# A change to a kernel

A Trainium2 kernel in raw Bass. Each change is traced through the code before it is run; then its result is given, and at the end why.

## The inputs

From the reference program:

~~~python
kernel_name = 'mk_recurrent_d1_jaxref_r8_0e30f8'
~~~

The reference program's inputs, by name, type and shape:

~~~text
L0_attn_x: float32 [4, 512, 256]
L0_attn_Wq: float32 [256, 128]
L0_attn_Wk: float32 [256, 128]
L0_attn_Wkg1: float32 [256, 16]
L0_attn_Wkg2: float32 [16, 128]
L0_attn_bkg2: float32 [128]
L0_attn_Wv: float32 [256, 256]
L0_attn_Wg: float32 [256, 256]
L0_attn_bg: float32 [256]
L0_attn_Wo: float32 [256, 256]
L0_attn_ln1_w: float32 [256]
L0_attn_ln2_w: float32 [256]
L0_attn_W1: float32 [256, 704]
L0_attn_W3: float32 [256, 704]
L0_attn_W2: float32 [704, 256]
L0_ffn_router_w: float32 [16, 256]
L0_ffn_expert_bias: float32 [16]
L0_ffn_gate_proj: float32 [16, 256, 224]
L0_ffn_up_proj: float32 [16, 256, 224]
L0_ffn_down_proj: float32 [16, 224, 256]
~~~

## The kernel

This version passes the check below. Parts that the changes do not touch are left out, as marked.

~~~python
from contextlib import ExitStack
import concourse.bass as bass
from concourse import mybir
F32 = mybir.dt.float32
F32R = mybir.dt.float32r
F16 = mybir.dt.float16
I32 = mybir.dt.int32
U32 = mybir.dt.uint32
ALU = mybir.AluOpType
ACT = mybir.ActivationFunctionType
AX = mybir.AxisListType
P = 128
# ... lines 13 to 28 left out
def build_block(nc, x, Wq, Wk, Wkg1, Wkg2, bkg2, Wv, Wg, bg, Wo, ln1_w, ln2_w, W1, W3, W2,
                router_w, expert_bias, gate_proj, up_proj, down_proj, out):
    B, L, D = x.shape
    T = B * L
    NT = T // P
    TPB = L // P
    KC = D // P
    E, _, I = gate_proj.shape
    F = W1.shape[1]
    QK = Wq.shape[1]
    R = Wkg1.shape[1]
    H = 16
    KD = QK // H
    HD = D // H
    DH = HD // KC
# ... lines 44 to 56 left out
    QC, KCOL, ZC, VC, GC = 0, QK, 2 * QK, 3 * QK, 3 * QK + D
    WA = 3 * QK + 2 * D
    FT = [(c * P, min(P, F - c * P)) for c in range((F + P - 1) // P)]
    NF = len(FT)
    FULL = F // P * P
# ... lines 62 to 69 left out
    with ExitStack() as ctx:
# ... lines 71 to 91 left out
        ln1 = sb("ln1", [P, KC], F32)
        ln2 = sb("ln2", [P, KC], F32)
        bz = sb("bz", [P, 1], F32)
        bgT = sb("bgT", [P, KC], F32)
        eb = sb("eb", [P, E], F32)
        bst = sb("bst", [P, NT, 6], F32)
        mv = sb("mv", [P, NT, 2], F32)
        bz_neg = sb("bz_neg", [P, 1], F32)
# ... lines 100 to 120 left out
        w_a = sb("w_a", [P, 2, KC, WA], F16, pre)
        rw = sb("rw", [P, 2, KC, E], F16, pre)
        pre1 = ExitStack()
        wa_raw = sb("wa_raw", [P, KC, WA], F32, pre1)
        wk2 = sb("wk2", [R, QK], F32, pre1)
        wk1 = sb("wk1", [P, KC, R], F32, pre1)
        wk1T = sb("wk1T", [R, KC, P], F32, pre1)
# ... lines 128 to 170 left out
        sq = sb("sq", [P, TPB, D], F32, att)
# ... lines 172 to 176 left out
        on = sb("on", [P, TPB, D], F32, att)
        an2 = sb("an2", [P, TPB, D], F32, att)
        ghead = [sb(f"ghead{i}", [P, TPB * H], F32, att) for i in range(3)]
        grow = [sb(f"grow{i}", [P, TPB], F32, att) for i in range(4)]
# ... lines 181 to 186 left out
        sb("fill2", [P, KC * T + KC * D - UN * ROW], F32)
        xT = sb("xT", [P, 2, 2, KC, P], F16)
        y = sb("y", [P, UN, D], F32)
# ... lines 190 to 192 left out
        xback_f = sb("xback", [P, NT, D], F32)
        wd = sb("wd", [HK, E, IC, D], F32)
        sum_f = w_gu_f[:, :, :].rearrange("p e n -> p (e n)")
        turn_ps = ctx.enter_context(nc.psum_tensor("turn_ps", [P, 2, 512], F32))
        mm_ps = ctx.enter_context(nc.psum_tensor("mm_ps", [P, 4, 512], F32))
        sum_ps = ctx.enter_context(nc.psum_tensor("sum_ps", [P, 2, 512], F32))
        PS = T0, T1 = [turn_ps[:, i, :] for i in range(2)]
        M = [mm_ps[:, i, :] for i in range(4)]
        O0, O1 = [sum_ps[:, i, :] for i in range(2)]
# ... lines 202 to 208 stand in the diff
            scatter zero_row bz_neg wv_mean wv_ready dve_max vt_ready vt_out0 vt_out1 prep_done vr_in0 vr_in1
            k_bank a_bank kv_ready st_ready qs_ready gla_used oT_evac pool_turn act_turn tpo_ready sq_ready
            head_dve on_ready tpb_ready gs_ready og_ready wo_ready xb_ready ms_ready
            row_dve row_rstd an2_ready tpn_ready an2hi_ready an2lo_ready gu_ready sg_ready hf_ready w2_ready xc_ready y_zero ew_ready ewh_ready wd_in xt_ready xh_ready xe_ready eg_ready sl_ready
# ... lines 213 to 218 left out
        vt_out = [s["vt_out0"], s["vt_out1"]]
# ... lines 220 to 223 left out
        def rsqrt_newton_neg(step, r, neg_half_v, t):
            for n in range(NEWTON):
                step(nc.vector.tensor_tensor(t, r, r, ALU.mult))
                step(nc.vector.tensor_tensor(t, t, neg_half_v, ALU.mult))
                ins = nc.vector.scalar_tensor_tensor(out=r, in0=t, scalar=1.5, in1=r, op0=ALU.add, op1=ALU.mult)
                if n < NEWTON - 1:
# ... lines 230 to 254 stand in the diff
            return p + 1 if i == G0_OUT and p < B - 1 else None
        def triple(pe, out_ap, pairs):
            for n, (lhsT, rhs) in enumerate(pairs):
                last = nc.tensor.matmul(out_ap, lhsT, rhs, start=(n == 0), stop=(n == len(pairs) - 1))
            return last
        U = HD // 2
        SCATTER_FROM = 2
        TOK = lambda b: bass.ds(b * L, L)
        TILES = lambda b, i=0, n=TPB: bass.ds(b * TPB + i, n)
        pair_bc = lambda ap: ap.rearrange("p (a l) -> p a l", a=1).to_broadcast((P, 2, L))
        QUARTER = P // 4
        PER = QUARTER // H
        def value_dim(u, j):
            n = 2 * u + j
            return n // DH * DH + n % 4 * PER + n % DH // 4
# ... lines 270 to 272 left out
        def turns(eng, step_fn):
            batch = lambda i: i if 0 <= i < B else None
            for it in range(1, B + 2):
                for u in range(U):
                    step_fn(batch(it), batch(it - 1), batch(it - 2), u)
        head4 = lambda ap: ap.rearrange("p (t h) -> p t h", t=TPB)
        def attention_over(eng):
            eng.wait_ge(s["xc_ready"], 2 * B + 2)
        GROUPS = SLOT_TILES // UN
        def expert(eng, t):
            return eng.value_load(tile_expert[0:1, bass.ds(t, 1)], min_val=0, max_val=E - 1)
        PIECES = NT // 2
        TPP = NT // PIECES
        ysum = [sum_f[:, c * TPP * D:(c + 1) * TPP * D] for c in range(PIECES)]
        ysum2 = [sum_f[:, (PIECES + c) * TPP * D:(PIECES + c + 1) * TPP * D] for c in range(PIECES)]
        xback = [xback_f[:, c * TPP:(c + 1) * TPP, :].rearrange("p t d -> p (t d)") for c in range(PIECES)]
        def experts_at(c, u):
            if not isinstance(c, int):
                return ()
            e = (c - B + 2) * U + u - 1
            return (E - 2, E - 1) if e == E - 2 else (e,) if e >= 0 else ()
        block = ctx.enter_context(nc.Block())
        @block.sync
        def _(sp):
# ... lines 297 to 308 stand in the diff
                sp.dma_start(w13_raw[:, :, 2 * FULL + i * REST:2 * FULL + (i + 1) * REST],
                             w_rows[:, :, FULL:F]).then_inc(s["w13_in"], 16)
            for c in range(KC):
                sp.dma_start(wo[:, c, :], bass.AP(tensor=Wo.tensor, offset=Wo.offset + c * DH * D,
                                                      ap=[[D, DH], [HD * D, H], [1, D]])).then_inc(s["wo_in"], 16)
            nfull = F // P
            sp.dma_start(w2[:, 0:nfull, :], W2[0:nfull * P].rearrange("(c p) n -> p c n", p=P)).then_inc(s["w2_in"], 16)
            sp.dma_start(w2[HP[-1], nfull, :], W2[nfull * P:F]).then_inc(s["w2_in"], 16)
            sp.sem_inc(vt_out[0], 16)
            sp.sem_inc(vt_out[1], 16)
            def store_values(b, c):
                sp.wait_ge(s["vt_ready"], b * 2 + (c + 1))
# ... lines 321 to 329 stand in the diff
                    src = v_dram[bass.ds(b, 1), value_dim(u, j)].rearrange("b h l -> (b h) l")
                    sp.dma_start(vrep[:, u % 2, j, :], bass.AP(tensor=src.tensor, offset=src.offset,
                                                               ap=[[0, KD], [L, H], [1, L]])).then_inc(vr_in[u % 2], 16)
            for c in range(2):
# ... lines 334 to 336 left out
            for u in range(U):
                load_values((u + 2) // U, (u + 2) % U)
                for p, i in outs_at(u):
                    if i in (V0_OUT, V1_OUT):
                        store_values(p, i - V0_OUT)
            for b in range(1, B):
                for u in range(2 if b == 1 else 0, U):
                    load_values(b, u)
            sp.wait_ge(s["gla_used"], U * B + 2)
            sp.wait_ge(s["y_zero"], 16 * U)
            def load_gate_up(e):
                for i, w in enumerate((gate_proj, up_proj)):
                    sp.dma_start(gu_raw[:, e + 1, :, i * I:(i + 1) * I],
# ... lines 350 to 352 left out
            def load_down(e0, e1):
                sp.dma_start(wd[:, e0:e1, :, :].rearrange("p e i d -> p (e i) d"),
                             down_proj[e0:e1].rearrange("e (i p) d -> p (e i) d", p=HK)).then_inc(s["wd_in"], 16)
            def load_rows(g, u):
                sp.dma_start(X[:, u, :], rows_dram[bass.ds((g * UN + u) * P, P), :]).then_inc(x_in[u], 16)
            sp.wait_ge(s["tpn_ready"], KC * B)
            sp.wait_ge(s["scatter"], 16 * (NT * TOP + NPAD))
# ... lines 360 to 362 left out
            sp.wait_ge(s["gu_ready"], 2 * NF * B)
            load_down(E - 2, E)
            attention_over(sp)
            sp.dma_start(xback_f[:, :, :], xr).then_inc(s["xr_in"], 16)
            with sp.Fori(1, GROUPS) as g:
                for u in range(UN):
                    sp.wait_ge(s["y_slots"], g * UN + (u + 3))
                    load_rows(g, u)
            for i in range(2):
                sp.wait_ge(y_out[i], 16 * SLOT_TILES // 2)
            sp.wait_ge(s["eg_ready"], SLOT_TILES + 2)
            for c in range(PIECES):
                for i, dst in enumerate((ysum, ysum2)):
                    sp.dma_start(dst[c].rearrange("p (t d) -> p t d", t=TPP),
                                 y_dram[i].rearrange("(t p) d -> p t d", p=P)[:, c * TPP:(c + 1) * TPP, :])\
                        .then_inc(x_in[c], 16)
            for c in range(PIECES):
                sp.wait_ge(s["out_ready"], c + 1)
                sp.dma_start(outr[:, c * TPP:(c + 1) * TPP, :], ysum[c].rearrange("p (t d) -> p t d", t=TPP))\
                    .then_inc(s["out_done"], 16)
            sp.wait_ge(s["out_done"], 16 * PIECES)
        @block.gpsimd
        def _(pool):
# ... lines 386 to 398 left out
            step(nc.gpsimd.iota(head_i[:, :], pattern=[[-1, H]], base=H, channel_multiplier=1))
# ... lines 400 to 407 left out
            nc.gpsimd.iota(tile_no[:, :], pattern=[[1, SLOT_TILES]], base=0, channel_multiplier=0,
                           allow_small_or_imprecise_dtypes=True).then_inc(s["const_pool"], 1)
            def normed_rows(t):
                nc.gpsimd.tensor_scalar(rows[:, t, 0:D], xn[:, t, :], rsq[:, 1, t:t + 1], shift[:, 1, t:t + 1], ALU.mult,
                                        ALU.add).then_inc(s["an_ready"], 1)
            def decay_sum(p):
                pool.wait_ge(s["z_ready"], p + 1)
                nc.gpsimd.tensor_tensor(zr[:, :], zr[:, :], ze[:, :], ALU.add).then_inc(s["zs_ready"], 1)
            pool.wait_ge(s["ln_ready"], 1)
            for t in range(TPB):
# ... lines 418 to 424 stand in the diff
                pool.wait_ge(s["gla_used"], a * U + (u + 1))
                pool.sem_inc(s["pool_turn"], 1)
                nc.gpsimd.tensor_tensor(qs[:, u % 2, :, :], st[:, u % 2, :, :], pair_bc(q_sb[:, TOK(a)]),
                                        ALU.mult).then_inc(s["qs_ready"], 1)
            def mlp_weights(c, part):
                raw = w13_raw[:, c, :]
                if part == 0:
                    step(nc.gpsimd.tensor_scalar(raw, raw, ln2[:, c:c + 1], 1.0, ALU.mult, ALU.mult))
                if part == 1:
                    step(nc.gpsimd.tensor_scalar(w13[:, 0, c, :], raw, 1.0, 1.0, ALU.mult, ALU.mult))
                if part == 2:
                    step(nc.gpsimd.tensor_tensor(w13[:, 1, c, :], raw, w13[:, 0, c, :], ALU.subtract))
# ... lines 437 to 450 stand in the diff
            def scatter(n):
                for _, (t, j) in zip(range(n), scatters):
                    nc.gpsimd.indirect_dma_start(
                        rows_dram, bass.IndirectOffsetOnAxis(ap=slot_u[:, j, t:t + 1], axis=0),
                        rows[:, t, :], None).then_inc(s["scatter"], 16)
            def scatter_pads(n):
                for _, i in zip(range(n), pads):
                    nc.gpsimd.indirect_dma_start(
                        rows_dram, bass.IndirectOffsetOnAxis(ap=pad_u[:, i:i + 1], axis=0),
                        zrow[:, :], None).then_inc(s["scatter"], 16)
            def step_fn(a, b, c, u):
                if a is not None:
                    if u == 0:
                        pool.wait_ge(s["evac_act"], len(ACT_NTH) * a + ACT_NTH[Q_OUT])
# ... lines 465 to 471 left out
                if b == B - 1 and u < U // 2:
# ... lines 473 to 475 left out
            pool.wait_ge(s["pool_turn"], U * B)
# ... lines 477 to 479 left out
            def add_out(g, u):
# ... lines 481 to 483 left out
                nc.gpsimd.indirect_dma_start(
                    y_dram[u % 2], bass.IndirectOffsetOnAxis(ap=X[:, u, TOKEN_C:TOKEN_C + 1].bitcast(U32), axis=0),
# ... lines 486 to 492 left out
            for c in range(PIECES):
                pool.wait_ge(s["fin_mul"], c + 1)
                nc.gpsimd.tensor_tensor(ysum[c], ysum[c], xback[c], ALU.add).then_inc(s["out_ready"], 1)
# ... lines 496 to 526 stand in the diff
                              zrow[:, 0:w].rearrange("p (a c) -> p a c", a=1).to_broadcast((P, n, w))).then_inc(s[sem_], 16)
            def high_rows(p):
                for c in range(KC):
                    act.wait_ge(s["tp_ready"], p * KC + (c + 1))
                    if p >= 2:
                        act.wait_ge(s["proj_ready"], (p - 1) * OUTS)
                    nc.scalar.activation(anT[:, p % 2, 0, c, :], PS[c], ACT.Copy).then_inc(s["anhi_ready"], 1)
            def decay(p):
                act.wait_ge(s["zs_ready"], p + 1)
# ... lines 536 to 542 stand in the diff
                act.wait_ge(s["proj_ready"], p * OUTS + (i + 1))
                if i == Z_OUT:
                    nc.scalar.activation(zr[:, :], bank_of(p, i), ACT.Relu, scale=-1.0, bias=bz_neg[:, 0:1])
                    nc.scalar.activation(ze[:, :], bank_of(p, i), ACT.Abs, bias=bz[:, 0:1]).then_inc(s["evac_act"], 1)
                    act.wait_ge(s["evac_act"], len(ACT_NTH) * p + 1)
                    nc.scalar.activation(ze[:, :], ze[:, :], ACT.Exp, scale=-1.0).then_inc(s["act_chain"], 1)
                    act.wait_ge(s["act_chain"], p + 1)
                    nc.scalar.activation(ze[:, :], ze[:, :], ACT.Ln, bias=1.0).then_inc(s["z_ready"], 1)
                if i == K_OUT and p == 0:
                    nc.scalar.activation(K_BANK, bank_of(p, i), ACT.Copy).then_inc(s["evac_act"], 1)
                    act.sem_inc(s["k_bank"], 1)
                if i == K_OUT and p > 0:
                    nc.scalar.activation(k_sb[:, TOK(p)], bank_of(p, i), ACT.Copy).then_inc(s["evac_act"], 1)
                if i == Q_OUT:
                    nc.scalar.activation(q_sb[:, TOK(p)], bank_of(p, i), ACT.Copy).then_inc(s["evac_act"], 1)
                if i in (G0_OUT, G1_OUT):
                    c = i - G0_OUT
                    nc.scalar.activation(g_sb[:, c, TOK(p)], bank_of(p, i), ACT.Identity,
                                         bias=bgT[:, c:c + 1]).then_inc(s["evac_act"], 1)
            def fill_bank(bank, src, a, ready):
                nc.scalar.activation(bank, src[:, TOK(a)], ACT.Copy).then_inc(s[ready], 1)
            def value_half(a, half):
                act.wait_ge(s["gla_used"], a * U + (2 + (8 if half else 4)))
                wait(act, s["tpo_ready"], a * 2)
                nc.scalar.activation(oT[:, half, :], O0, ACT.Copy).then_inc(s["oT_evac"], 1)
# ... lines 568 to 574 stand in the diff
            for u in range(U):
                for p, i in outs_at(u):
                    if turned_before(p, i):
                        high_rows(turned_before(p, i))
                    take_out(p, i)
                for t in (2 * u, 2 * u + 1):
                    act.wait_ge(s["an_ready"], t + 1)
                    nc.scalar.activation(xn[:, t, :], xn[:, t, :], ACT.Identity, scale=rsq[:, 0, t:t + 1],
# ... lines 583 to 590 left out
            act.wait_ge(s["evac_act"], len(ACT_NTH) * B)
            act.wait_ge(s["a_ready"], B - 1)
# ... lines 593 to 600 left out
            def rows_high(g, u):
# ... lines 602 to 604 left out
                nc.scalar.activation(xT[:, u % 2, 0, :, :].rearrange("p c n -> p (c n)"), PS[u % 2][:, 0:KC * P],
                                     ACT.Copy).then_inc(s["xh_ready"], 1)
            def gate_silu(c, m):
                act.wait_ge(s["gu_ready"], c * 2 * NF + (2 * m + 1))
                act.wait_ge(s["hf_ready"], c * NF + (m + 1))
                nc.scalar.activation(sg[HP[m], m % 2, :], M[2 * m % NBANK][0:FT[m][1], :], ACT.Silu).then_inc(s["sg_ready"], 1)
            def step_fn(a, b, c, u):
# ... lines 612 to 616 left out
                if b is not None:
                    if u == 0:
                        wait(act, s["on_ready"], b * 2)
                        for i in range(2):
                            act.wait_ge(s["tpo_ready"], b * 2 + (i + 1))
                            nc.scalar.activation(
                                sq[:, 2 * i:2 * i + 2, :].rearrange("p t (h d) -> p t d h", d=HD),
                                PS[i].rearrange("p (t d h) -> p t d h", t=2, d=HD), ACT.Square).then_inc(s["sq_ready"], 1)
# ... lines 625 to 635 left out
                    if u == 7:
# ... lines 637 to 639 left out
                        for t in range(TPB):
                            nc.scalar.activation(an2[:, t, :], xn[:, TILES(b, t, 1), :].rearrange("p a d -> p (a d)"), ACT.Copy,
                                                 scale=grow[1][:, t:t + 1]).then_inc(s["an2_ready"], 1)
                if a is not None and u == U - 1 and a + 1 < B:
                    next_banks(a)
                if b is not None and u == 7:
                    for i in range(KC):
# ... lines 647 to 649 left out
                        nc.scalar.activation(an2T[:, 0, i, :], PS[i], ACT.Copy).then_inc(s["an2hi_ready"], 1)
# ... lines 651 to 655 left out
                for e in experts_at(c, u):
                    act.wait_ge(raw_in[e // 2], 64)
                    wait(act, s["ew_ready"], e)
                    nc.scalar.activation(w_gu[:, e, 0, :, :], gu_raw[:, e + 1, :, :], ACT.Copy).then_inc(s["ewh_ready"], 1)
            turns(act, step_fn)
            act.wait_ge(s["act_turn"], 4 * B)
# ... lines 662 to 670 left out
            def tile_rest(g, u):
# ... lines 672 to 674 left out
                nc.scalar.activation(hT[:, u % 2, :, :], M[2 + u % 2][0:HK, 0:IC * P].rearrange("p (i n) -> p i n", i=IC),
                                     ACT.Copy).then_inc(s["he_ready"], 1)
            def tile_out(g, u):
# ... lines 678 to 682 left out
                nc.scalar.activation(y[:, u, :], sum_ps[:, u % 2, 0:D], ACT.Copy, scale=X[:, u, bass.ds(e + WEIGHT_C, 1)])\
# ... lines 684 to 708 left out
        def _(dve):
            step = sem_chain(dve, s["dve_chain"], 0)
            mean, var = mv[:, :, 0], mv[:, :, 1]
            def statistics(c):
                dve.wait_ge(xq[c], 16)
                for t in range(c * TPB, (c + 1) * TPB):
                    nc.vector.bn_stats(bst[:, t, :], xn[:, t, :]).then_inc(s["stats"], 1)
            def scales(t0, t1, stats):
                ts = slice(t0, t1)
                dve.wait_ge(s["stats"], stats)
                for t in range(t0, t1):
                    nc.vector.bn_aggr(mv[:, t, :], bst[:, t, :]).then_inc(s["stats"], 1)
                dve.wait_ge(s["stats"], stats + (t1 - t0))
                nc.vector.tensor_scalar(nhalf[:, 0, ts], var[:, ts], -0.5, -0.5 * EPS, ALU.mult, ALU.add)\
                    .then_inc(s["ln_chain"], 1)
                step(nc.vector.tensor_scalar(nhalf[:, 1, ts], var[:, ts], -0.5 * (1.0 + EPS), -0.5 * EPS * EPS, ALU.mult, ALU.add))
                step(rsqrt_seed(step, rsq[:, :, ts], nhalf[:, :, ts], NEG_HALF_MAGIC))
                step(rsqrt_newton_neg(step, rsq[:, :, ts], nhalf[:, :, ts], rsq_t[:, :, ts]))
                step(nc.vector.scalar_tensor_tensor(
# ... lines 728 to 740 stand in the diff
            nc.vector.tensor_scalar(wv_mean[:, :, :], wv_mean[:, :, :], -1.0 / HD, None, ALU.mult).then_inc(s["wv_mean"], 1)
# ... lines 742 to 768 stand in the diff
                    nc.vector.tensor_tensor(anT[:, p % 2, 1, c, :], PS[c], anT[:, p % 2, 0, c, :],
                                            ALU.subtract).then_inc(s["anlo_ready"], 1)
            def take_out(p, i):
                if i not in DVE_NTH:
                    return
                dve.wait_ge(s["proj_ready"], p * OUTS + (i + 1))
                if i == LG_OUT:
                    ts = slice(p * TPB, (p + 1) * TPB)
                    nc.vector.tensor_tensor(lg[:, ts, :], bank_of(p, i)[:, 0:TPB * E].rearrange("p (t e) -> p t e", e=E),
                                            rows[:, ts, SCALE_C:SCALE_C + 1].to_broadcast((P, TPB, E)),
                                            ALU.mult).then_inc(s["evac_dve"], 1)
                if i in (V0_OUT, V1_OUT):
                    c = i - V0_OUT
                    dve.wait_ge(vt_out[c], 16 * (p + 1))
# ... lines 783 to 797 stand in the diff
            def recurrence(a, u):
                r = u % 2
                dve.wait_ge(vr_in[r], a * 16 * U + 32 * (u // 2 + 1))
                dve.wait_ge(s["st_ready"], a * 2 * U + (2 * u + 2))
# ... lines 802 to 805 left out
                yield
# ... lines 807 to 810 left out
                for j in range(2):
                    nc.vector.tensor_tensor_scan(st[:, r, j, :], A_BANK, kv[:, r, j, :], 0.0,
                                                 ALU.mult, ALU.add).then_inc(s["st_ready"], 1)
                    if j == 0:
                        yield
            FIRST = 6
# ... lines 817 to 822 stand in the diff
                    take_out(p, i)
            def recurrences_beside_routing():
                for a, u in ((0, FIRST), (0, FIRST + 1), (1, 0), (1, 1)):
                    yield from recurrence(a, u)
                    yield
            beside = recurrences_beside_routing()
            step = sem_chain(dve, s["dve_chain"], step(None), between=lambda: next(beside, None))
            dve.wait_ge(s["proj_ready"], OUTS * B)
            dve.wait_ge(s["evac_dve"], len(DVE_NTH) * B)
            step(nc.vector.tensor_tensor(lg[:, :, :], lg[:, :, :],
                                         eb[:, :].rearrange("p (a e) -> p a e", a=1).to_broadcast((P, NT, E)), ALU.add))
# ... lines 834 to 837 left out
            un = lambda ap: ap.rearrange("p (t a) -> p t a", a=1).to_broadcast((P, NT, E))
            flat = lambda ap: ap.rearrange("p t e -> p (t e)")
            nc.vector.tensor_tensor(prod[:, :, :], lg[:, :, :], un(mx[:, :]), ALU.subtract).then_inc(s["ex_in"], 1)
            v4 = m8[:, :, TOP - 1:TOP].to_broadcast((P, NT, E))
# ... lines 842 to 857 left out
            CUM = M[0][:, 0:NT * E].rearrange("p (t e) -> p t e", e=E)
            TOT = M[0][:, NT * E:2 * NT * E].rearrange("p (t e) -> p e t", e=E)
# ... lines 860 to 862 left out
            step(nc.vector.tensor_tensor(over[:, :, :], inc[:, :, NT - 1:NT].to_broadcast((P, E, NT)),
# ... lines 864 to 866 left out
            step(nc.vector.tensor_tensor(base[:, :], ntc[:, :], ntl[:, :], ALU.subtract))
# ... lines 868 to 904 left out
            for c in range(2):
                dve.wait_ge(vt_out[c], 16 * (B + 1))
            dve.sem_inc(s["hf_ready"], 2)
            dve.sem_inc(s["xc_ready"], 2)
            def split_low(c, u):
                for e in experts_at(c, u - 1):
                    dve.wait_ge(s["ewh_ready"], e + 1)
                    nc.vector.tensor_tensor(w_gu[:, e, 1, :, :], gu_raw[:, e + 1, :, :], w_gu[:, e, 0, :, :],
                                            ALU.subtract).then_inc(s["ew_ready"], 1)
            dve.sem_inc(s["xe_ready"], 2)
            def rows_out(g, u):
                dve.wait_ge(s["xh_ready"], g * UN + (u + 3))
                nc.vector.tensor_tensor(xT[:, u % 2, 1, :, :].rearrange("p c n -> p (c n)"), PS[u % 2][:, 0:KC * P],
                                        xT[:, u % 2, 0, :, :].rearrange("p c n -> p (c n)"), ALU.subtract).then_inc(s["xe_ready"], 1)
# ... lines 919 to 927 left out
            def add_mlp(c):
                for i in range(2):
                    dve.wait_ge(s["w2_ready"], c * 2 + (i + 3))
                    xt = xn[:, TILES(c, 2 * i, 2), :].rearrange("p t d -> p (t d)")
                    nc.vector.tensor_tensor(xt, M[(2 * NF - 1 + i) % NBANK], xt, ALU.add).then_inc(s["xc_ready"], 1)
            def step_fn(a, b, c, u):
# ... lines 934 to 945 left out
                if b is not None:
# ... lines 947 to 954 left out
                    if u == 3:
                        for i in range(2):
                            nc.vector.tensor_tensor(
# ... lines 958 to 960 left out
                                .to_broadcast((P, 2, HD, H)), ALU.mult).then_inc(s["on_ready"], 1)
# ... lines 962 to 973 left out
                    if u == 7:
                        for i in range(KC):
                            dve.wait_ge(s["an2hi_ready"], b * KC + (i + 1))
                            nc.vector.tensor_tensor(an2T[:, 1, i, :], PS[i], an2T[:, 0, i, :],
                                                    ALU.subtract).then_inc(s["an2lo_ready"], 1)
# ... lines 979 to 997 left out
            def hidden(g, u):
                dve.wait_ge(s["sl_ready"], g * UN + (u + 1))
                dve.wait_ge(s["ht_ready"], g * UN + (u + 1))
                nc.vector.scalar_tensor_tensor(out=h[:, u % 2, :], in0=M[u % 2][:, I:2 * I], scalar=X[:, u, SCALE_C:SCALE_C + 1],
# ... lines 1002 to 1023 left out
        def _(pe):
            pe.wait_ge(s["const_pool"], 1)
            pe.wait_ge(s["wz_in"], 48)
            for c in range(KC):
                last = nc.tensor.transpose(WK1p[:, c, :], wk1[:, c, :], ident[:, :])
            last.then_inc(s["wk1_t"], 1)
            for c in range(KC):
                last = nc.tensor.transpose(RWp[:, c, :], rw_raw[:, c * P:(c + 1) * P], ident[0:E, 0:E])
            last.then_inc(s["rw_t"], 1)
            pe.wait_ge(s["wk1_copied"], 1)
            for c in range(KC):
                last = nc.tensor.matmul(Zp[:, c, :], wk1T[:, c, :], wk2[:, :], start=True, stop=True)
# ... lines 1036 to 1038 left out
            def turn_rows(p):
                wait(pe, s["anlo_ready"], p * KC)
                for t in range(TPB):
                    pe.wait_ge(s["an_ready"], p * TPB + (t + 1))
                    for c in range(KC):
                        last = nc.tensor.transpose(PS[c][:, t * P:(t + 1) * P], rows[:, p * TPB + t, c * P:(c + 1) * P], ident[:, :])
                        if t == TPB - 1:
                            last.then_inc(s["tp_ready"], 1)
# ... lines 1047 to 1052 stand in the diff
                if q >= 0 and before in DVE_NTH:
                    pe.wait_ge(s["evac_dve"], len(DVE_NTH) * q + DVE_NTH[before])
                if i == LG_OUT:
                    for t in range(TPB):
                        last = triple(pe, bank_of(p, i)[:, t * E:(t + 1) * E],
                                      [(anT[:, p % 2, hl, c, t * P:(t + 1) * P], rw[:, wl, c, :])
                                       for c in range(KC) for hl, wl in ((0, 0), (0, 1), (1, 0))])
                else:
                    col = COLS[i]
                    last = triple(pe, bank_of(p, i),
                                  [(w_a[:, wl, c, col:col + P], anT[:, p % 2, hl, c, :])
                                   for c in range(KC) for hl, wl in ((0, 0), (0, 1), (1, 0))])
                last.then_inc(s["proj_ready"], 1)
            def read_out(a, u):
# ... lines 1067 to 1069 left out
                for j in range(2):
                    dd = value_dim(u, j) % DH
                    rows_at, off = dd // PER * QUARTER, P - H - dd % PER * H
                    last = nc.tensor.matmul(O0[rows_at:rows_at + QUARTER, :], sumk[:, off:off + QUARTER], qs[:, u % 2, j, :],
# ... lines 1074 to 1080 stand in the diff
            pe.wait_ge(s["const_dve"], 1)
            for u in range(U):
                for p, i in outs_at(u):
                    if turned_before(p, i):
                        turn_rows(turned_before(p, i))
                    project(p, i)
                if u == U - 1:
                    pe.wait_ge(s["m16_ready"], 1)
                    pe.wait_ge(s["evac_act"], len(ACT_NTH) * B)
                    sel = M16[:, :, :].rearrange("p t e -> p (t e)")
                    nc.tensor.matmul(M[0][:, 0:NT * E], before16[:, :], sel, start=True, stop=True)
                    nc.tensor.matmul(M[0][:, NT * E:2 * NT * E], ones16[:, :], sel, start=True, stop=True).then_inc(s["cum_ready"], 1)
# ... lines 1093 to 1101 left out
            def w2_products(c, u):
                if isinstance(c, int) and c == B - 1 and u == 6:
                    pe.wait_ge(s["an2lo_ready"], KC * B)
# ... lines 1105 to 1107 left out
                for t in (2 * (u - NF), 2 * (u - NF) + 1):
                    last = triple(pe, M[(2 * NF - 1 + u - NF) % NBANK][:, (t % 2) * D:(t % 2 + 1) * D],
                                  [(h_mlp[HP[m], m, t * P:(t + 1) * P], w2[HP[m], m, :]) for m in range(NF)])
                last.then_inc(s["w2_ready"], 1)
            def gate_up_mlp(c, m):
# ... lines 1113 to 1119 left out
                for i in range(1 if last else 2):
# ... lines 1121 to 1124 left out
                    col = 2 * FULL if last else i * FULL + m * P
                    triple(pe, M[(2 * m + i) % NBANK],
# ... lines 1127 to 1240 left out
~~~

## The check

Each version is built for the chip and then run in the instruction-level simulator with its race detector on. The run must end, and the outputs must be finite and agree with the reference within bounds. A version can fail by a data race, a semaphore race, a deadlock, NaN or inf, wrong values, a read of memory that it has not written, or a refusal by the build. The simulator fills memory that was never written with NaN and refuses most reads of bytes that still belong to an earlier tile.

## Change 1, to the kernel above

~~~diff
--- before.py
+++ after.py
@@ -202,7 +202,7 @@
         K_BANK, A_BANK = M[3], O1
         NBANK = 3
         s = {n: sem(n) for n in """
-            const_pool const_dve x_in0 x_in1 x_in2 x_in3 wa_in wz_in small_in stats ln_chain ln_ready
+            const_pool const_dve x_in0 x_in1 x_in2 x_in3 wqk_in wv_in wg_in wz_in ln1_in bz_in bg_in late_in stats ln_chain ln_ready
             an_ready anhi_ready anlo_ready xn_ready wk1_t wk1_copied wz_ready rw_t wprep_act wprep_dve w13_in
             wo_in w2_in tp_ready proj_ready evac_act evac_dve z_ready zs_ready
             a_ready dve_chain pool_chain act_chain exp_ready m16_ready cum_ready route_ready pads_ready ex_in
@@ -230,25 +230,28 @@
                     step(ins)
             return ins
         xq = [s[f"x_in{c}"] for c in range(B)]
-        NSMALL = 2 + 1 + KC + 1
-        NWPREP = 4 * KC + KC + 1
-        WK1p = M[1][0:R, 0:KC * P].rearrange("p (c n) -> p c n", c=KC)
-        RWp = M[2][:, 0:KC * E].rearrange("p (c n) -> p c n", c=KC)
-        Zp = M[0][:, 0:KC * QK].rearrange("p (c n) -> p c n", c=KC)
+        WK1p = O0[0:R, 0:KC * P].rearrange("p (c n) -> p c n", c=KC)
+        RWp = O0[:, KC * P:KC * P + KC * E].rearrange("p (c n) -> p c n", c=KC)
+        Zp = M[3][:, 0:KC * QK].rearrange("p (c n) -> p c n", c=KC)
         def hk_view(ap, from_hk):
             return ap.rearrange("p (h k) -> p k h", k=KD) if from_hk else ap.rearrange("p (k h) -> p k h", k=KD)
-        def wparts(c, part):
-            yield (w_a[:, part, c, QC:QC + 2 * QK].rearrange("p (w k h) -> p w k h", w=2, k=KD),
-                   wa_raw[:, c, QC:QC + 2 * QK].rearrange("p (w h k) -> p w k h", w=2, k=KD))
-            yield (w_a[:, part, c, VC:VC + 2 * D].rearrange("p (w d h) -> p w d h", w=2, d=HD),
-                   wa_raw[:, c, VC:VC + 2 * D].rearrange("p (w h d) -> p w d h", w=2, d=HD))
-        Z_OUT, K_OUT, V0_OUT, V1_OUT, LG_OUT, Q_OUT, G0_OUT, G1_OUT = range(8)
+        def qk_view(ap):
+            return ap.rearrange("p (w k h) -> p w k h", w=2, k=KD)
+        def qk_raw(c):
+            return wa_raw[:, c, QC:QC + 2 * QK].rearrange("p (w h k) -> p w k h", w=2, k=KD)
+        def dh_view(c, part, col):
+            return w_a[:, part, c, col:col + D].rearrange("p (d h) -> p d h", d=HD)
+        def dh_raw(c, col):
+            return wa_raw[:, c, col:col + D].rearrange("p (h d) -> p d h", d=HD)
+        V0_OUT, V1_OUT, Z_OUT, K_OUT, LG_OUT, Q_OUT, G0_OUT, G1_OUT = range(8)
+        LOW_PARTS = {V0_OUT: 2 * KC, V1_OUT: 2 * KC, Z_OUT: 3 * KC, K_OUT: 3 * KC, LG_OUT: 3 * KC + 1, Q_OUT: 4 * KC + 1,
+                     G0_OUT: 5 * KC + 1, G1_OUT: 5 * KC + 1}
         OUTS = 8
         COLS = {Z_OUT: ZC, K_OUT: KCOL, V0_OUT: VC, V1_OUT: VC + P, Q_OUT: QC, G0_OUT: GC, G1_OUT: GC + P}
         ACT_NTH = {Z_OUT: 1, K_OUT: 2, Q_OUT: 3, G0_OUT: 4, G1_OUT: 5}
         DVE_NTH = {V0_OUT: 1, V1_OUT: 2, LG_OUT: 3}
         bank_of = lambda p, i: M[(p * OUTS + i) % NBANK]
-        STEP_ENDS = [7, 11, 14, 17, 20, 24, 24, 24]
+        STEP_ENDS = [5, 9, 13, 17, 21, 24, 24, 24]
         def outs_at(u):
             return [(1 + m // OUTS, m % OUTS) for m in range(STEP_ENDS[u - 1] if u else 0, STEP_ENDS[u])]
         def turned_before(p, i):
@@ -297,12 +300,22 @@
             def load_x(c):
                 sp.dma_start(xn[:, c * TPB:(c + 1) * TPB, :], xr[:, c * TPB:(c + 1) * TPB, :]).then_inc(xq[c], 16)
             load_x(0)
-            for w, col in ((Wv, VC), (Wg, GC)):
-                sp.dma_start(wa_raw[:, :, col:col + D], w.rearrange("(c p) n -> p c n", p=P)).then_inc(s["wa_in"], 16)
+            sp.dma_start(wa_raw[:, :, VC:VC + D], Wv.rearrange("(c p) n -> p c n", p=P)).then_inc(s["wv_in"], 16)
             for w, col in ((Wq, QC), (Wk, KCOL)):
-                sp.dma_start(wa_raw[:, :, col:col + QK], w.rearrange("(c p) n -> p c n", p=P)).then_inc(s["wa_in"], 16)
-            for c in range(1, B):
+                sp.dma_start(wa_raw[:, :, col:col + QK], w.rearrange("(c p) n -> p c n", p=P)).then_inc(s["wqk_in"], 16)
+            sp.dma_start(wa_raw[:, :, GC:GC + D], Wg.rearrange("(c p) n -> p c n", p=P)).then_inc(s["wg_in"], 16)
+            load_x(1)
+            def strided(w, offset, ap):
+                return bass.AP(tensor=w.tensor, offset=w.offset + offset, ap=ap)
+            with nc.allow_non_contiguous_dma(reason="a few hundred numbers"):
+                sp.dma_start(bz[:, :], strided(bkg2, 0, [[1, KD], [KD, H], [1, 1]])).then_inc(s["bz_in"], 16)
+                for c in range(KC):
+                    sp.dma_start(bgT[:, c:c + 1], strided(bg, c * DH, [[1, DH], [HD, H], [1, 1]])).then_inc(s["bg_in"], 16)
+            for c in range(2, B):
                 load_x(c)
+            with nc.allow_non_contiguous_dma(reason="a few hundred numbers"):
+                sp.dma_start(ln2[:, :], ln2_w.rearrange("(c p) -> p c", p=P)).then_inc(s["late_in"], 16)
+                sp.dma_start(eb[:, :], expert_bias.rearrange("(a e) -> a e", a=1).to_broadcast((P, E))).then_inc(s["late_in"], 16)
             for i, w in enumerate((W1, W3)):
                 w_rows = w.rearrange("(c p) n -> p c n", p=P)
                 sp.dma_start(w13_raw[:, :, i * FULL:(i + 1) * FULL], w_rows[:, :, 0:FULL]).then_inc(s["w13_in"], 16)
@@ -321,9 +334,8 @@
                 sp.dma_start(v_dram[bass.ds(b, 1), c * DH:(c + 1) * DH].rearrange("b d h l -> (b d h) l"),
                              vt[:, c, :]).then_inc(vt_out[c], 16)
             def load_values(b, u):
-                if u == 0:
-                    for c in range(2):
-                        sp.wait_ge(vt_out[c], 16 * (b + 2))
+                if u % 4 == 0:
+                    sp.wait_ge(vt_out[u // 4], 16 * (b + 2))
                 if b > 0 or u >= 2:
                     sp.wait_ge(s["kv_ready"], b * U + (u + 1))
                 for j in range(2):
@@ -418,7 +430,7 @@
                 normed_rows(t)
             decay_sum(0)
             pool.wait_ge(s["ln_ready"], 2)
-            for t in range(TPB, NT):
+            for t in range(TPB, 2 * TPB):
                 normed_rows(t)
             def product(a, u):
                 pool.wait_ge(s["st_ready"], a * 2 * U + (2 * u + 6))
@@ -437,14 +449,19 @@
             pool.sem_inc(s["qs_ready"], 2)
             pool.wait_ge(s["evac_act"], ACT_NTH[Q_OUT])
             pool.wait_ge(s["w13_in"], 64)
-            pool.wait_ge(s["small_in"], 16 * NSMALL)
+            pool.wait_ge(s["late_in"], 32)
             for u in range(U):
                 for p, i in outs_at(u):
                     if i == Z_OUT:
                         decay_sum(p)
                 product(0, u)
-                if 1 <= u <= 3 * KC:
-                    mlp_weights((u - 1) // 3, (u - 1) % 3)
+                if u == 0:
+                    pool.wait_ge(s["ln_ready"], 3)
+                if u < 2:
+                    for t in range((u + 2) * TPB, (u + 3) * TPB):
+                        normed_rows(t)
+                else:
+                    mlp_weights((u - 2) // 3, (u - 2) % 3)
             pool.sem_inc(s["prep_done"], 1)
             scatters = iter([(t, j) for t in range(NT) for j in range(TOP)])
             pads = iter(range(NPAD))
@@ -496,31 +513,33 @@
         @block.scalar
         def _(act):
             chain = sem_chain(act, s["act_chain"], 0)
+            with nc.allow_non_contiguous_dma(reason="a few hundred numbers"):
+                act.dma_start(ln1[:, :], ln1_w.rearrange("(c p) -> p c", p=P)).then_inc(s["ln1_in"], 16)
             act.dma_start(wk1[:, :, :], Wkg1.rearrange("(c p) n -> p c n", p=P)).then_inc(s["wz_in"], 16)
             act.dma_start(wk2[:, :], Wkg2).then_inc(s["wz_in"], 16)
             act.dma_start(rw_raw[:, :], router_w).then_inc(s["wz_in"], 16)
-            with nc.allow_non_contiguous_dma(reason="a few hundred numbers"):
-                act.dma_start(ln1[:, :], ln1_w.rearrange("(c p) -> p c", p=P)).then_inc(s["small_in"], 16)
-                act.dma_start(ln2[:, :], ln2_w.rearrange("(c p) -> p c", p=P)).then_inc(s["small_in"], 16)
-                def strided(w, offset, ap):
-                    return bass.AP(tensor=w.tensor, offset=w.offset + offset, ap=ap)
-                act.dma_start(bz[:, :], strided(bkg2, 0, [[1, KD], [KD, H], [1, 1]])).then_inc(s["small_in"], 16)
-                for c in range(KC):
-                    act.dma_start(bgT[:, c:c + 1], strided(bg, c * DH, [[1, DH], [HD, H], [1, 1]])).then_inc(s["small_in"], 16)
-                act.dma_start(eb[:, :], expert_bias.rearrange("(a e) -> a e", a=1).to_broadcast((P, E))).then_inc(s["small_in"], 16)
             nc.scalar.preload_act_table_set("natural_log_exp_and_others")
-            act.wait_ge(s["wa_in"], 64)
-            act.wait_ge(s["small_in"], 16 * NSMALL)
-            act.wait_ge(s["wv_ready"], 1)
+            act.wait_ge(s["ln1_in"], 16)
+            act.wait_ge(s["wqk_in"], 32)
             for c in range(KC):
-                for out_ap, in_ap in wparts(c, 0):
-                    nc.scalar.activation(out_ap, in_ap, ACT.Copy, scale=ln1[:, c:c + 1]).then_inc(s["wprep_act"], 1)
+                nc.scalar.activation(qk_view(w_a[:, 0, c, QC:QC + 2 * QK]), qk_raw(c), ACT.Copy,
+                                     scale=ln1[:, c:c + 1]).then_inc(s["wprep_act"], 1)
             act.wait_ge(s["wz_ready"], 1)
             for c in range(KC):
                 nc.scalar.activation(hk_view(w_a[:, 0, c, ZC:ZC + QK], False), hk_view(Zp[:, c, :], True), ACT.Copy,
                                      scale=ln1[:, c:c + 1]).then_inc(s["wprep_act"], 1)
-            act.wait_ge(s["rw_t"], 1)
-            nc.scalar.activation(rw[:, 0, :, :], RWp, ACT.Copy).then_inc(s["wprep_act"], 1)
+            act.wait_ge(s["wv_ready"], 1)
+            for c in range(KC):
+                nc.scalar.activation(dh_view(c, 0, VC), dh_raw(c, VC), ACT.Copy,
+                                     scale=ln1[:, c:c + 1]).then_inc(s["wprep_act"], 1)
+            def router_high():
+                act.wait_ge(s["rw_t"], 1)
+                nc.scalar.activation(rw[:, 0, :, :], RWp, ACT.Copy).then_inc(s["wprep_act"], 1)
+            def gate_weights():
+                act.wait_ge(s["wg_in"], 16)
+                for c in range(KC):
+                    nc.scalar.activation(dh_view(c, 0, GC), dh_raw(c, GC), ACT.Copy,
+                                         scale=ln1[:, c:c + 1]).then_inc(s["wprep_act"], 1)
             def zero(rows, sem_):
                 n, w = rows.shape[0] // P, rows.shape[1]
                 act.dma_start(rows.rearrange("(n p) c -> p n c", p=P),
@@ -536,7 +555,7 @@
                 nc.scalar.activation(A_BANK if p == 0 else a_sb[:, TOK(p)], zr[:, :], ACT.Exp,
                                      scale=-1.0 / NORMALIZER).then_inc(s["a_bank"] if p == 0 else s["a_ready"], 1)
             def take_out(p, i):
-                if i == V1_OUT:
+                if i == LG_OUT:
                     decay(p)
                 if i not in ACT_NTH:
                     return
@@ -568,7 +587,10 @@
             act.sem_inc(s["oT_evac"], 2)
             act.wait_ge(s["zero_row"], 1)
             high_rows(0)
+            router_high()
+            gate_weights()
             act.wait_ge(s["bz_neg"], 1)
+            act.wait_ge(s["bg_in"], 16 * KC)
             for i in range(OUTS):
                 take_out(0, i)
             high_rows(1)
@@ -728,13 +750,17 @@
                     out=shift[:, :, ts], in0=rsq[:, :, ts], scalar=-1.0,
                     in1=mv[:, ts, 0:1].rearrange("p t a -> p a t").to_broadcast((P, 2, t1 - t0)), op0=ALU.mult, op1=ALU.mult))
                 dve.sem_inc(s["ln_ready"], 1)
+            def row_scales(t0, t1):
+                ts = slice(t0, t1)
                 step(nc.vector.tensor_tensor(ctmp[:, ts], rsq[:, 0, ts], rsq[:, 1, ts], ALU.mult))
                 step(nc.vector.scalar_tensor_tensor(
                     out=rows[:, ts, SCALE_C:SCALE_C + 1].rearrange("p t a -> p (t a)"), in0=ctmp[:, ts], scalar=-2.0,
                     in1=nhalf[:, 1, ts], op0=ALU.mult, op1=ALU.mult))
             statistics(0)
             scales(0, TPB, TPB)
-            dve.wait_ge(s["wa_in"], 64)
+            dve.wait_ge(s["wk1_t"], 1)
+            nc.vector.tensor_copy(wk1T[:, :, :], WK1p).then_inc(s["wk1_copied"], 1)
+            dve.wait_ge(s["wv_in"], 16)
             wv = wa_raw[:, :, VC:VC + D].rearrange("p c (h d) -> p c h d", d=HD)
             nc.vector.tensor_reduce(wv_mean[:, :, :], wv, AX.X, ALU.add).then_inc(s["wv_mean"], 1)
             dve.wait_ge(s["wv_mean"], 1)
@@ -742,27 +768,28 @@
             dve.wait_ge(s["wv_mean"], 2)
             nc.vector.tensor_tensor(wv, wv, wv_mean[:, :, :].rearrange("p c (h a) -> p c h a", a=1)
                                     .to_broadcast((P, KC, H, HD)), ALU.add).then_inc(s["wv_ready"], 1)
-            dve.wait_ge(s["wk1_t"], 1)
-            nc.vector.tensor_copy(wk1T[:, :, :], WK1p).then_inc(s["wk1_copied"], 1)
-            dve.wait_ge(s["small_in"], 16 * NSMALL)
-            nc.vector.tensor_scalar(bz_neg[:, :], bz[:, :], -1.0, None, ALU.mult).then_inc(s["bz_neg"], 1)
-            dve.wait_ge(s["wv_ready"], 1)
-            n = 0
-            for c in range(KC):
-                for (lo_ap, in_ap), (hi_ap, _) in zip(wparts(c, 1), wparts(c, 0)):
-                    n += 1
-                    dve.wait_ge(s["wprep_act"], n)
-                    for w in range(2):
-                        nc.vector.scalar_tensor_tensor(out=lo_ap[:, w], in0=in_ap[:, w], scalar=ln1[:, c:c + 1], in1=hi_ap[:, w],
-                                                       op0=ALU.mult, op1=ALU.subtract).then_inc(s["wprep_dve"], 1)
-            n += KC
-            dve.wait_ge(s["wprep_act"], n)
-            for c in range(KC):
-                nc.vector.scalar_tensor_tensor(out=hk_view(w_a[:, 1, c, ZC:ZC + QK], False), in0=hk_view(Zp[:, c, :], True),
-                                               scalar=ln1[:, c:c + 1], in1=hk_view(w_a[:, 0, c, ZC:ZC + QK], False),
-                                               op0=ALU.mult, op1=ALU.subtract).then_inc(s["wprep_dve"], 1)
-            dve.wait_ge(s["wprep_act"], n + 1)
-            nc.vector.tensor_tensor(rw[:, 1, :, :], RWp, rw[:, 0, :, :], ALU.subtract).then_inc(s["wprep_dve"], 1)
+            dve.wait_ge(s["ln1_in"], 16)
+            def qk_low(w):
+                for c in range(KC):
+                    dve.wait_ge(s["wprep_act"], c + 1)
+                    nc.vector.scalar_tensor_tensor(out=qk_view(w_a[:, 1, c, QC:QC + 2 * QK])[:, w], in0=qk_raw(c)[:, w],
+                                                   scalar=ln1[:, c:c + 1], in1=qk_view(w_a[:, 0, c, QC:QC + 2 * QK])[:, w],
+                                                   op0=ALU.mult, op1=ALU.subtract).then_inc(s["wprep_dve"], 1)
+            def dh_low(col, before):
+                for c in range(KC):
+                    dve.wait_ge(s["wprep_act"], before + c + 1)
+                    nc.vector.scalar_tensor_tensor(out=dh_view(c, 1, col), in0=dh_raw(c, col), scalar=ln1[:, c:c + 1],
+                                                   in1=dh_view(c, 0, col),
+                                                   op0=ALU.mult, op1=ALU.subtract).then_inc(s["wprep_dve"], 1)
+            def decay_low():
+                dve.wait_ge(s["wprep_act"], 2 * KC)
+                for c in range(KC):
+                    nc.vector.scalar_tensor_tensor(out=hk_view(w_a[:, 1, c, ZC:ZC + QK], False), in0=hk_view(Zp[:, c, :], True),
+                                                   scalar=ln1[:, c:c + 1], in1=hk_view(w_a[:, 0, c, ZC:ZC + QK], False),
+                                                   op0=ALU.mult, op1=ALU.subtract).then_inc(s["wprep_dve"], 1)
+            def router_low():
+                dve.wait_ge(s["wprep_act"], 3 * KC + 1)
+                nc.vector.tensor_tensor(rw[:, 1, :, :], RWp, rw[:, 0, :, :], ALU.subtract).then_inc(s["wprep_dve"], 1)
             def low_rows(p):
                 for c in range(KC):
                     dve.wait_ge(s["anhi_ready"], p * KC + (c + 1))
@@ -783,15 +810,24 @@
                     nc.vector.tensor_copy(vt[:, c, :], bank_of(p, i)).then_inc(s["evac_dve"], 1)
                     dve.wait_ge(s["evac_dve"], len(DVE_NTH) * p + DVE_NTH[i])
                     dve.sem_inc(s["vt_ready"], 1)
+            qk_low(1)
+            dh_low(VC, 2 * KC)
             low_rows(0)
+            decay_low()
+            router_low()
+            qk_low(0)
+            dve.wait_ge(s["bz_in"], 16)
+            nc.vector.tensor_scalar(bz_neg[:, :], bz[:, :], -1.0, None, ALU.mult).then_inc(s["bz_neg"], 1)
+            take_out(0, V0_OUT)
+            dh_low(GC, 3 * KC + 1)
+            take_out(0, V1_OUT)
+            row_scales(0, TPB)
+            take_out(0, LG_OUT)
             dve.wait_ge(s["const_pool"], 1)
             step(nc.vector.tensor_scalar(head_m[:, :], head_i[:, :], H - 1, None, ALU.bitwise_and))
             nc.vector.tensor_scalar(sumk[:, P - H:P], head_m[:, :], 0.0, KS, ALU.is_equal, ALU.mult).then_inc(s["const_dve"], 1)
-            for c in range(1, B):
-                statistics(c)
-            for i in range(OUTS):
-                take_out(0, i)
-            scales(TPB, NT, TPB + NT)
+            statistics(1)
+            scales(TPB, 2 * TPB, 3 * TPB)
             low_rows(1)
             dve.sem_inc(s["kv_ready"], 2)
             dve.sem_inc(s["st_ready"], 4)
@@ -817,6 +853,13 @@
             for u in range(FIRST):
                 for _ in recurrence(0, u):
                     pass
+                if u == 0:
+                    row_scales(TPB, 2 * TPB)
+                    statistics(2)
+                    statistics(3)
+                if u == 1:
+                    scales(2 * TPB, NT, 6 * TPB)
+                    row_scales(2 * TPB, NT)
                 for p, i in outs_at(u):
                     if turned_before(p, i):
                         low_rows(turned_before(p, i))
@@ -1047,6 +1090,8 @@
             def project(p, i):
                 if i == 0:
                     pe.wait_ge(s["anlo_ready"], (p + 1) * KC)
+                if p == 0:
+                    pe.wait_ge(s["wprep_dve"], LOW_PARTS[i])
                 q, before = divmod(p * OUTS + i - NBANK, OUTS)
                 if q >= 0 and before in ACT_NTH:
                     pe.wait_ge(s["evac_act"], len(ACT_NTH) * q + ACT_NTH[before])
@@ -1074,7 +1119,6 @@
                                             start=(dd % PER == 0), stop=(dd % PER == PER - 1), tile_position=(0, rows_at))
                 last.then_inc(s["gla_used"], 1)
             turn_rows(0)
-            pe.wait_ge(s["wprep_dve"], NWPREP)
             for i in range(OUTS):
                 project(0, i)
             turn_rows(1)
~~~

### Trace

1. The diff, in order.
- Semaphores: `wa_in`, `small_in` go; `wqk_in wv_in wg_in ln1_in bz_in bg_in late_in` come.
- PSUM setup views: `WK1p` M[1] to O0, `RWp` M[2] to O0, `Zp` M[0] to M[3].
- Outputs are renumbered V0, V1, Z, K, LG, Q, G0, G1; `LOW_PARTS` and a new `STEP_ENDS` appear.
- SP: load order changes, small loads move there, and `load_values` waits on one half.
- Pool: `normed_rows` for tiles 8..15 moves into the loop, and `mlp_weights` moves to u=2..7.
- ACT: preparation is split up; `decay` moves to LG; `router_high` and `gate_weights` follow `high_rows(0)`.
- DVE: low parts are split, `row_scales` is separated, and statistics 2 and 3 move into the loop.
- PE: `project` waits on `LOW_PARTS` instead of `NWPREP`.

2. Sizes. The last `STEP_ENDS` of 24 = 3*8 gives B=4. The code's counts fit TPB=4, KC=2, D=256, U=8, QK=128, NBANK=3. `KC * P` is 256 columns, so `RWp` starts at column 256 of O0. `Zp` takes 256 columns of M[3].

3. Do the weight counts match? ACT increments `wprep_act` as qk 1-2, Z 3-4, V 5-6, router 7, gate 8-9. DVE waits are `c + 1` for qk, `before + c + 1` = 5,6 for V, `2 * KC` = 4 for Z, 7 for router, 8,9 for gate. DVE increments `wprep_dve` as `qk_low(1)` 2, V 4, Z 6, router 7, `qk_low(0)` 9, gate 11. `LOW_PARTS` holds V 4, Z and K 6, LG 7, Q 9, G 11. Each matches, and K is the w=1 half done first.

4. Is K_BANK (M[3]) overwritten while `Zp` is read? ACT writes it after `proj_ready` for K. PE issues K only at `wprep_dve` 6, after both `decay_low` reads. ACT's own Zp reads come before DVE's wait for 4. Closed by `pe.wait_ge(s["wprep_dve"], LOW_PARTS[i])`.

5. Projection banks. For p=0: K waits for V0's evacuation (`evac_dve` 1), LG for V1 (2), Q for Z (`evac_act` 1), G0 for K (2), G1 for LG (`evac_dve` 3). For p=1, V0 waits for Q (`evac_act` 3). The NTH numbers remain increasing in the new order, so the counts hold.

6. Constants.
- `ln1`: ACT and DVE both wait for `ln1_in`.
- `bz`: DVE waits for `bz_in`, and ACT waits for `bz_neg` after it.
- `bgT`: ACT waits for `16 * KC` over KC loads.
- `ln2`: Pool waits for `late_in` 32.
- `eb`: does DVE read it unordered? Pool waits for `late_in` before normalising tiles 8..15; `an_ready` leads to PE's `turn_rows(2)`, then `proj_ready`, then DVE's `proj_ready >= OUTS*B`. Ordered.

7. Statistics. `statistics(0)` reaches 4 and `scales` 8. `statistics(1)` reaches 12 = `3 * TPB`, its aggregates 16. Statistics 2 and 3 reach 24 = `6 * TPB`, then 32. `ln_ready` reaches 1, 2, 3, as Pool waits. SCALE_C for p=1 is written at u=0 before LG (m=4 < 5); p=2's LG is m=12, taken at u=2, after `row_scales(2 * TPB, NT)` at u=1.

8. Is there a cycle around `ln_ready` 3? Pool does `product(0,0)` and waits; DVE gives 3 after `recurrence(0,1)`. The printed waits of that recurrence need `st_ready` 4, already pre-incremented, and `vr_in`, fed by SP. Unprinted lines 802-810 may hold more; `qs_ready` is pre-incremented by 2. PE's `turn_rows(2)` at u=1 needs `an_ready` 9..12, which Pool then gives; DVE's `low_rows(2)` comes later in u=1. `turn_rows(3)` at u=3 needs 13..16, given by Pool at u=1 after `st_ready` 8. No cycle in the printed lines. For `decay(1)` at u=0, Pool's `decay_sum(1)` sits before its product, since Z (m=2) is in `outs_at(0)`. For p=2, Z (m=10) and LG (m=12) both fall at u=2.

9. Value loads. For u<4, `n = 2u+j` <= 7, so `value_dim` is in the first half, covered by `vt_out[0]`; u=4 waits for `vt_out[1]`. Could `store_values(1,1)`, issued earlier, meet the u=4 wait of 32 partially? DVE increments `vt_ready` for it only after `vt_out[1] >= 32`, so the first store has landed. The printed setup finishes b=0's stores before the loop, if the lines left out there wait for both. Closed.

10. Pool's `mlp_weights` runs for u=2..7 with (0,0)...(1,2), six parts as before. `xn` overwritten by ACT waits for `an_ready`, which follows the DVE statistics. Whether anything shares bytes with `wa_raw` is in lines left out and cannot be judged.

11. The moved PSUM views. PE issues `transpose(WK1p[:, c, :], ...)` then `last.then_inc(s["wk1_t"], 1)`, and immediately `transpose(RWp[:, c, :], rw_raw...)` then `rw_t`. Its next wait, `pe.wait_ge(s["wk1_copied"], 1)`, comes after the RWp transposes. DVE does `dve.wait_ge(s["wk1_t"], 1)` and `tensor_copy(wk1T[:, :, :], WK1p)`. Are the copy and the RWp transposes ordered? DVE has no `rw_t` wait, and `wk1_t` covers only the first group. Nothing orders them. Bytes: WK1p is columns 0..255 of O0, partitions 0..R-1; RWp is columns from 256, all 128 partitions. The bytes are disjoint, but the bank is the same and so is quadrant 0. Before the change the views were in M[1] and M[2], different banks, so the missing order was harmless.

12. Does disjointness save it? The Trainium skill's PSUM page says that a TensorE write and a VectorE read in one bank and quadrant collide even at different columns, and it requires guarding by bank and quadrant, not by address. Does timing save it? DVE reaches the copy after `statistics(0)` and the long `scales` chain, while PE needs only `wz_in` and `const_pool`; the transposes probably finish first. That gap is timing, not a semaphore. A detector working from ordering reports it; one working from actual overlap may not.

13. Other users of O0. ACT's `router_high` waits for `rw_t`; `router_low` waits for `wprep_act` 7. `read_out` on PE follows its wait for `wprep_dve` 7 or more. These are ordered.

14. Weighing. Counts, banks of the projections, constants and waits close. The one fault found is the unordered DVE read of WK1p against PE writes of RWp in bank O0, near the start. It is certain as a missing order and only possible as a simultaneous access, so a pass remains plausible. The forecast is a bank conflict reported as a race.

Verdict before the run: it fails with a data race (chance of passing: 45 in 100).

### Result

The version failed with a data race.

~~~text
PsumBankConflict: PSUM bank conflict (core 0): DVE READ(sum_ps) and the earlier PE WRITE(sum_ps) both use PSUM bank 6, partitions 0-31, and nothing orders them: the earlier instruction is PE instruction #4 and engine DVE is only synchronized with PE instructions through #2.
Prior Instruction I-4337 :  PE Matmult out=[dt.float32@sum_ps_set+272:[[1024, 128], [1, 16]]] in=[dt.float32@ident_set:[[128, 16], [1, 16]], dt.float32@rw_raw_set+128:[[256, 16], [1, 128]]] start_tensor_calc=True stop_tensor_calc=True is_transpose=True tile_size=(32, 128) tile_position=(0, 0)  update:S[rw_t]++1
Current Instruction I-3138 : DVE TensorCopy wait:S[wk1_t]>=1 out=[dt.float32@wk1T_set:[[256, 16], [1, 256]]] in=[dt.float32@sum_ps_set:[[1024, 16], [1, 256]]]  update:S[wk1_copied]++1
  Fil
~~~

## Trying a fix

Step 11 found this. Instruction #4, the `rw_t` transpose, writes `sum_ps` from column 272 on partitions 0-31 of bank 6; DVE's `wk1T` copy has PE covered only through #2, by `wk1_t`. DVE must wait for `rw_t`; that keeps the moved views.

~~~diff
--- before.py
+++ after.py
@@ -760,4 +760,5 @@
             scales(0, TPB, TPB)
             dve.wait_ge(s["wk1_t"], 1)
+            dve.wait_ge(s["rw_t"], 1)
             nc.vector.tensor_copy(wk1T[:, :, :], WK1p).then_inc(s["wk1_copied"], 1)
             dve.wait_ge(s["wv_in"], 16)
~~~

The `rw_t` increment sits on the last `RWp` transpose, so the copy now follows every setup write of O0. PE reaches that increment before it waits for `wk1_copied`, so no cycle arises; no count or space changes. ACT's later read of O0 follows the copy through `wk1_copied` and `wz_ready`. The remaining risk is a second fault in left-out lines, likely from the reuse of preparation memory or the new order. Chance of passing: 77 in 100.

The patched version passed the check.

The run confirms that the added `rw_t` wait cures the missing order in the simulator; the patched version was not run on a chip. It gives up starting the `wk1T` copy before the `RWp` transposes end. "DVE must wait for `rw_t`" is too strong: PE could instead wait for `wk1_copied` before the `RWp` transposes. The `wk1_t` wait stays, though the later `rw_t` now implies it. By the message, instruction #4 writes all 128 partitions; partitions 0-31 are only the quadrant that it shares with the copy, which reads 16 partitions.

## Why change 1 failed

The deciding rule is on the Trainium skill's PSUM page: order accesses by bank and quadrant, not by address. The same PE and DVE lines, without the wait, were safe before the change because `M[1]` and `M[2]` are different banks. On a chip, that page reports a collision error when two such accesses overlap in time, and mostly wrong data for the reader; whether these would overlap was not run.

The trace in hindsight. Steps 11 and 12 decided it, and they hold: one found the unguarded pair and the other applied the rule.

The message settles step 12's doubt about the checker: a missing order is enough, with no overlap shown. "The transposes probably finish first" was a guess about timing. Step 9's "The printed setup finishes b=0's stores before the loop" rested on a loop body that is left out. Step 8 left part of the recurrence open, and step 10 left open whether other buffers share the bytes of `wa_raw`; the patched version shows no fault there in the simulator.

To carry over. When a change moves PSUM views into one bank, check that every two accesses by different engines to the same quadrant of that bank are ordered, reads against reads included. It is not enough that a reader follows the group that fills its own columns.
